# A change to a kernel

A Trainium2 kernel in raw Bass. Each change is traced through the code before it is run; then its result is given, and at the end why.

## The inputs

The reference program's inputs, by name, type and shape:

~~~text
x: float32 [12500, 64]
src: int32 [212500]
dst: int32 [212500]
edge_attr_64: float32 [212500, 64]
edge_type_8: int32 [212500]
L0_gnn_W1: float32 [64, 128]
L0_gnn_b1: float32 [128]
L0_gnn_gamma: float32 [128]
L0_gnn_bn_beta: float32 [128]
L0_gnn_W2: float32 [128, 64]
L0_gnn_b2: float32 [64]
L0_gnn_scale: float32 [1]
L1_gnn_W: float32 [64, 128]
L1_gnn_b: float32 [64]
L2_gnn_W: float32 [64, 64]
L2_gnn_c: float32 [1]
L3_gnn_conv_weights: float32 [8, 4, 64, 16]
L3_gnn_attn_l: float32 [8, 4, 16]
L3_gnn_attn_r: float32 [8, 4, 16]
L3_gnn_h_bias: float32 [64]
~~~

## The kernel

This version passes the check below. Parts that the changes do not touch are left out, as marked.

~~~python
from contextlib import ExitStack
import concourse.bass as bass
from concourse import mybir
F32 = mybir.dt.float32
BF16 = mybir.dt.bfloat16
I32 = mybir.dt.int32
ALU = mybir.AluOpType
ACT = mybir.ActivationFunctionType
AX = mybir.AxisListType.X
N, E, D, H = 12500, 212500, 64, 128
RELS, HEADS, DH = 8, 4, 16
P = 128
NP, NB = 125, 100
TILES = 4
W = P * TILES
SLOTS = 4
# ... lines 17 to 22 left out
STARTS = PER // P
# ... lines 24 to 30 left out
BLOCKS = -(-N // P)
# ... lines 32 to 47 left out
HOT = STREAMS * BLOCKS
HALVES = 2
# ... lines 50 to 58 left out
def build(nc, x, src, dst, edge_attr, edge_type, w0a, b0a, gamma, beta, w0b, b0b, scale0,
          w1, b1, w2, c2, w3, al3, ar3, b3, out):
    with ExitStack() as whole:
# ... lines 62 to 75 left out
        tail = dram("tail", (W, D), F32)
# ... lines 77 to 90 left out
        ident = sb("ident", [P, P], F32)
# ... lines 92 to 99 left out
        X = sb("X", [NP, NB, D], F32)
        Hn = sb("Hn", [NP, NB, D], F32)
        T = sb("T", [NP, NB, D], F32)
# ... lines 103 to 126 left out
        def edge_rows(a, c):
            return a[bass.ds(c * W, W), :].rearrange("(p k) f -> p k f", k=TILES)
# ... lines 129 to 142 left out
            def step(ins):
                count[0] += 1
                ins.then_inc(sem, 1)
                eng.wait_ge(sem, count[0])
# ... lines 147 to 150 left out
        def layernorm_relu(dve, step, small, xin, hout, var_ready, std_ready, k=1, at=slice(0, NB)):
            v = nc.vector
            m, r, xa, ha, ta = small[:, 0, at], small[:, 1, at], xin[:, at, :], hout[:, at, :], T[:, at, :]
# ... lines 154 to 161 left out
        with nc.cleanup_on_exit(), ExitStack() as ctx:
# ... lines 163 to 194 left out
            ps_hist = ctx.enter_context(nc.psum_tensor("ps_hist", [NP, 512], F32))
# ... lines 196 to 199 left out
            with nc.Block() as block:
                @block.sync
                def _(sp):
# ... lines 203 to 209 left out
                    for p0, p1 in ((0, EVEN), (EVEN, NP)):
                        sp.dma_start(X[p0:p1, :, :], nodes(x)[p0:p1]).then_inc(got_x, 16)
# ... lines 212 to 220 left out
                def _(pe):
                    pe.wait_ge(listed, 1)
                    for j in range(STARTS):
                        mm = nc.tensor.matmul(ps_hist[:, 0:NB], hot_p[:, j, :], hot_b[:, j, :], start=j == 0, stop=j == STARTS - 1)
                    mm.then_inc(counted, 1)
# ... lines 226 to 228 left out
                def _(act):
                    act.wait_ge(padded, 6)
                    act.dma_start(tail[TAIL:W, :].rearrange("(a r) f -> a (r f)", r=TILES),
                                  zeros[0:(W - TAIL) // TILES, 0:TILES * D]).then_inc(cleared, 16)
                    act.dma_start(tail[0:TAIL, :], edge_attr[FULL * W:E, :]).then_inc(cleared, 16)
# ... lines 234 to 238 left out
                def _(pool):
# ... lines 240 to 246 left out
                    pool.memset(ident[:, :], 0.0).then_inc(mask_step, 1)
                    pool.memset(above_f[:, :], 1.0).then_inc(mask_step, 1)
                    pool.wait_ge(mask_step, 2)
                    pool.affine_select(out=ident[:, :], in_=ident[:, :], compare_op=ALU.not_equal, fill=1.0,
# ... lines 251 to 271 left out
                def _(dve):
# ... lines 273 to 322 left out
                    step(v.tensor_copy(ident_b[:, :], ident[:, :]))
# ... lines 324 to 331 left out
        idx_all = sb("idx_all", [P, HALVES, STEPS, TILES], I32)
        with nc.cleanup_on_exit(), ExitStack() as ctx:
            node_i = sb("node_i", [NP, NB], I32, ctx)
            node_f = sb("node_f", [NP, NB], F32, ctx)
            rows_p = sb("rows_p", [P, NB, P], F32, ctx)
            rows_g = rows_p[0:NP, :, :]
            upto = sb("upto", [NP, NB], F32, ctx)
            before = sb("before", [NP, NB], F32, ctx)
            small = sb("small0", [NP, 2, NB], F32, ctx)
            gathered = counter("gathered0 gathered1 gathered2 gathered3", ctx)
            named, ran, prev_in, prev_out, normed, put, upto_ready, var_ready, std_ready = counter(
                "named ran prev_in prev_out normed put upto_ready var_ready std_ready", ctx)
            upto_d = dram("upto_d", (N + 1,), F32)
            zero1 = sb("zero1", [1, 1], F32, ctx)
            far_row = sb("far_row", [NP, NB], F32, ctx)
            crossing = sb("crossing", [NP, 2, NB], F32, ctx)
            cross_p = sb("cross_p", [NP, 2], F32, ctx)
            ones_c = sb("ones_c", [NP, 1], F32, ctx)
            ps_cross = ctx.enter_context(nc.psum_tensor("ps_cross", [1, 512], F32))
            cross_in, cross_out = counter("cross_in cross_out", ctx)
            consts, got_idx = counter("consts got_idx_all", ctx)
            with nc.Block() as block:
                @block.tensor
                def _(pe):
                    pe.wait_ge(cross_in, 1)
                    nc.tensor.matmul(ps_cross[:, 0:2], ones_c[:, :], cross_p[:, :], start=True, stop=True).then_inc(cross_out, 1)
                @block.scalar
                def _(act):
                    act.wait_ge(consts, 1)
                    layernorm_std(act, small, eps5[:, :], var_ready, std_ready)
                @block.sync
                def _(sp):
                    load_indices(sp, src_g, got_idx)
                    sp.wait_ge(normed, 1)
                    sp.dma_start(nodes(table0), Hn[:, :, :]).then_inc(put, 16)
                    sp.wait_ge(upto_ready, 1)
                    sp.dma_start(upto_d[1:N + 1].rearrange("(p b) -> p b", p=NP), upto[:, :]).then_inc(prev_out, 16)
                    sp.dma_start(upto_d[0:1].rearrange("(a b) -> a b", a=1), zero1[:, :]).then_inc(prev_out, 16)
                    sp.wait_ge(prev_out, 32)
                    sp.dma_start(before[:, :], upto_d[0:N].rearrange("(p b) -> p b", p=NP)).then_inc(prev_in, 16)
                    sp.wait_ge(put, 16)
                    sp.wait_ge(prev_in, 16)
                    sp.wait_ge(got_idx, 16 * HALVES * IDX_PIECES)
                @block.gpsimd
                def _(pool):
                    pool.memset(eps5[:, :], 1e-5).then_inc(consts, 1)
                    pool.wait_ge(consts, 1)
                    pool.iota(node_i[:, :], pattern=[[1, NB]], base=0, channel_multiplier=NB).then_inc(named, 1)
                    pool.iota(first_row[:, :], pattern=[[2, NB]], base=EP - 2 * N, channel_multiplier=2 * NB).then_inc(named, 1)
                    for b in range(NB):
                        pool.indirect_dma_start(out=rows_p[:, b, :], out_offset=None,
                                                in_=dst_i.rearrange("(r n) -> r n", n=P),
                                                in_offset=bass.IndirectOffsetOnAxis(ap=row_i[:, b:b + 1], axis=0)).then_inc(gathered[b * 4 // NB], 16)
                    for q in range(4):
                        pool.wait_ge(gathered[q], 16 * NB // 4)
                @block.vector
                def _(dve):
# ... lines 389 to 394 stand in the diff
                    step(v.tensor_scalar(far_row[:, :], node_f[:, :], float(EP), None, ALU.add))
                    layernorm_relu(dve, step, small, X, Hn, var_ready, std_ready)
                    dve.sem_inc(normed, 1)
                    step(v.memset(last_edge[:, :], 0))
                    for q in range(4):
                        at = slice(q * NB // 4, (q + 1) * NB // 4)
                        dve.wait_ge(gathered[q], 16 * NB // 4)
                        step(v.tensor_tensor(rows_g[:, at, :], rows_g[:, at, :],
                                             node_f[:, at][:, :, None].broadcast_to([NP, NB // 4, P]), ALU.is_le))
                        step(v.reduce_sum(upto[:, at], rows_g[:, at, :], AX))
                    step(v.tensor_copy(node_f[:, :], row_i[0:NP, :]))
                    step(v.scalar_tensor_tensor(upto[:, :], node_f[:, :], float(P), upto[:, :], ALU.mult, ALU.add))
                    dve.sem_inc(upto_ready, 1)
                    step(v.tensor_scalar(last_edge[0:NP, :], upto[:, :], -1.0, 0.0, ALU.add, ALU.max))
                    dve.wait_ge(prev_in, 16)
                    over = node_f
                    step(v.tensor_scalar(crossing[:, 0, :], before[:, :], float(HALF), None, ALU.is_lt))
                    step(v.tensor_scalar(crossing[:, 1, :], upto[:, :], float(HALF), None, ALU.is_gt))
                    step(v.tensor_tensor(over[:, :], crossing[:, 0, :], crossing[:, 1, :], ALU.mult))
                    step(v.scalar_tensor_tensor(crossing[:, 0, :], upto[:, :], -float(EP), over[:, :], ALU.add, ALU.mult))
                    step(v.tensor_tensor(crossing[:, 1, :], before[:, :], over[:, :], ALU.mult))
                    step(v.reduce_sum(cross_p[:, :], crossing[:, :, :], AX))
                    dve.sem_inc(cross_in, 1)
                    step(v.tensor_tensor(far_row[:, :], far_row[:, :], before[:, :], ALU.subtract))
                    step(v.tensor_tensor(over[:, :], upto[:, :], before[:, :], ALU.is_le))
                    step(v.tensor_tensor(far_row[:, :], far_row[:, :], over[:, :], ALU.mult))
                    step(v.tensor_tensor(far_row[:, :], far_row[:, :], before[:, :], ALU.add))
                    step(v.tensor_scalar(over[:, :], far_row[:, :], float(HALF), None, ALU.is_ge))
                    step(v.scalar_tensor_tensor(far_row[:, :], over[:, :], 0.5 - HALF, far_row[:, :], ALU.mult, ALU.add))
                    step(v.tensor_scalar(first_row[0:NP, :], far_row[:, :], float(HALVES), None, ALU.mult))
                    dve.wait_ge(cross_out, 1)
                    step(v.tensor_scalar(cross_i[:, 0:1], ps_cross[:, 0:1], float(EP - 1), None, ALU.add))
                    step(v.tensor_copy(cross_i[:, 1:2], ps_cross[:, 1:2]))
                    step(v.tensor_tensor(before[:, :], upto[:, :], before[:, :], ALU.subtract))
                    step(v.tensor_scalar(has_edge[:, :], before[:, :], 1.0, None, ALU.min))
                    step(v.tensor_scalar(before[:, :], before[:, :], 1.0, None, ALU.max))
                    step(v.reciprocal(inv_deg[:, :], before[:, :]))
        sorting = ExitStack()
        keeping = ExitStack()
        TALL = -(-NT // P)
        lists = sb("lists", [P, max(PARTS * SORTED, TALL * P)], F32, keeping)
        in_runs = lists[:, 0:PARTS * SORTED].rearrange("p (g n) -> p g n", g=PARTS)
        recs = lists[:, 0:TALL * P].rearrange("p (q n) -> p q n", n=P)
        base = sb("base", [P, PARTS, BLOCKS], F32, sorting)
        counts = ExitStack()
        count_b = sb("count_b", [P, 2, HOT], BF16, counts)
        def steps(eng, n, *stages):
            deep = -(-(max(lag for lag, _ in stages) + SLOTS) // SLOTS) * SLOTS
            def peeled(those):
                for s in those:
                    for lag, stage in stages:
                        if 0 <= s - lag < n:
                            stage(s - lag, (s - lag) % SLOTS, (s - lag) // SLOTS)
            peeled(range(deep))
            turns = (n - deep) // SLOTS
            with eng.Fori(0, turns) as i:
                for j in range(SLOTS):
                    for lag, stage in stages:
                        c = deep + j - lag
                        stage(i * SLOTS + c, c % SLOTS, i + c // SLOTS)
            peeled(range(deep + turns * SLOTS, n + deep))
        def slot_free(eng, sem, c, each=1, ago=2):
            if not (isinstance(c, int) and c < ago):
                eng.wait_ge(sem, c * each + (1 - ago) * each)
        def written_out(n, *stages):
            for s in range(n + max(lag for lag, _ in stages)):
                for lag, stage in stages:
                    if 0 <= s - lag < n:
                        stage(s - lag, (s - lag) % SLOTS, (s - lag) // SLOTS)
        def softmax_edges(layer):
            rel = layer == 3
            GW = D + HEADS if rel else D
            LATER = 1 if rel else 0
            SCORES = 2
            with nc.cleanup_on_exit(), ExitStack() as ctx:
                def psum(name, shape):
                    return ctx.enter_context(nc.psum_tensor(f"{name}_{layer}", shape, F32))
                def buf(name, shape, dt=F32):
                    return sb(f"{name}_{layer}", shape, dt, ctx)
                def sem(name):
                    return nc.alloc_semaphore(name=f"{name}_{layer}")
                part_b = buf("part_b", [P, SLOTS, W], BF16)
                rows = buf("rows", [P, SLOTS, TILES, HALVES * GW])
                if rel:
                    v_e = buf("v_e", [P, SLOTS, TILES, HALVES * REL_HEADS])
                    wide = buf("wide", [P, 2, TILES, HALVES * D])
                    marks = buf("marks", [HALVES * REL_HEADS, SLOTS, W, 2], BF16)
# ... lines 482 to 488 stand in the diff
                ex = buf("ex", [P, W])
                weighted = buf("weighted", [P, W])
                sums = buf("sums", [P, 2, 2, W])
                out_e = buf("out_e", [P, SLOTS, HALVES, TILES, 2 * D])
                state_b = buf("state_b", [D, 3])
                apart = buf("apart", [D, 3])
                joined = buf("joined", [D, 2])
                if not rel:
                    hot = buf("hot", [P, 2, 2, STREAMS, BLOCKS], BF16)
                    ps_count = psum("ps_count", [P, 2, W])
                    ps_bins = psum("ps_bins", [P, W])[:, 0:BLOCKS]
                    binned, counted, noted = (sem(n) for n in "binned counted noted".split())
                ps_score = psum("ps_score", [P, SCORES, W])
                ps_ex = psum("ps_ex", [P, W])
                ps_out = psum("ps_out", [P, 2, W])
                if rel:
                    ps_mult = psum("ps_mult", [P, 2, W])
                    ps_v = psum("ps_v", [HALVES * REL_HEADS, W])
                got_mask, got_edge, got_rows, put, put_top = ([sem(f"{n}{b}") for b in range(SLOTS)] for n in (
                    "got_mask", "got_edge", "got_rows", "put", "put_top"))
                seeded, v_turned, v_spread, v_kept, v_own, widened, turned, masked, moved, bent, carried, topped, lowered, diffed, exped, \
                    weighed, summed, back, copied, issue, pe_turn, got_b, parted, powered, merged, m_step, put_cross = (
                        sem(n) for n in (
                            "seeded v_turned v_spread v_kept v_own widened turned masked moved bent carried topped lowered diffed exped "
                            "weighed summed back copied issue pe_turn got_b parted powered merged m_step put_cross").split())
                scan_out = scan3 if rel else scan0
                ROWS = 16 * HALVES * TILES
                rows_read = turned
                END = (STEPS - 1) % 2
                with nc.Block() as block:
                    @block.sync
                    def _(sp):
                        if rel:
                            first = sp.value_load(cross_i[0:1, 1:2], min_val=0, max_val=HALF - 1)
                            sp.dma_start(v_last[REL_HEADS:2 * REL_HEADS, :],
                                         at_first[bass.ds(first * HALVES, 1), :].rearrange("a f -> f a"),
                                         allow_slow_non_contiguous=True).then_inc(seeded, 16)
                        def load(c, b, r):
                            if rel:
                                slot_free(sp, v_own, c, ago=SLOTS)
                                sp.dma_start(v_e[:, b, :, :], at_first[bass.ds(c * (W * HALVES), W * HALVES), :].rearrange(
                                    "(p k h) f -> p k (h f)", p=P, k=TILES)).then_inc(got_edge[b], 16)
                                for h in range(HALVES):
                                    sp.dma_start(marks[h * REL_HEADS:(h + 1) * REL_HEADS, b, :, :],
                                                 mark_row(c + h * STEPS)).then_inc(got_edge[b], 16)
# ... lines 534 to 541 stand in the diff
                            for h in range(HALVES):
                                sp.dma_start(part_b[h * D:(h + 1) * D, b, :],
                                             row(part, c + h * STEPS).broadcast_to([D, W])).then_inc(got_mask[b], 16)
                        written_out(STEPS, (1, load))
                        for b in range(SLOTS):
                            sp.wait_ge(put[b], 32 * (STEPS // SLOTS))
                            sp.wait_ge(put_top[b], 16 * (STEPS // SLOTS))
                        last_b = sp.value_load(cross_i[0:1, 0:1], min_val=HALF, max_val=EP - 1)
                        sp.dma_start(state_b[:, 0:1], max_b[:, bass.ds(last_b - HALF, 1)],
                                     allow_slow_non_contiguous=True).then_inc(got_b, 16)
                        for j in range(2):
                            sp.dma_start(state_b[:, 1 + j:2 + j],
                                         scan_out[bass.ds(last_b, 1), j * D:(j + 1) * D].rearrange("a f -> f a"),
                                         allow_slow_non_contiguous=True).then_inc(got_b, 16)
                        sp.wait_ge(merged, 1)
                        for j in range(2):
                            sp.dma_start(scan_out[bass.ds(last_b, 1), j * D:(j + 1) * D].rearrange("a f -> f a"),
                                         joined[:, j:j + 1], allow_slow_non_contiguous=True).then_inc(put_cross, 16)
                        sp.wait_ge(put_cross, 32)
                    @block.gpsimd
                    def _(pool):
                        for c in range(STEPS):
                            b = c % SLOTS
                            slot_free(pool, rows_read, c, ago=SLOTS)
                            for k in range(TILES):
                                for h in range(HALVES):
                                    pool.indirect_dma_start(
                                        out=rows[:, b, k, h * GW:(h + 1) * GW], out_offset=None,
                                        in_=table3s.rearrange("n (q f) -> (n q) f", f=HEADS) if rel else table0,
                                        in_offset=bass.IndirectOffsetOnAxis(ap=idx_all[:, h, c, k:k + 1], axis=0)) \
                                        .then_inc(got_rows[b], 16)
                    @block.vector
                    def _(dve):
                        v = nc.vector
                        v.memset(top[:, 1, W:W + 1], NEG).then_inc(seeded, 1)
                        v.memset(sums[:, 1, :, W - 1:W], 0.0).then_inc(seeded, 1)
                        if rel:
                            v.memset(v_last[0:REL_HEADS, :], 0.0).then_inc(seeded, 1)
                        else:
                            v.tensor_copy(ps_bins, bins[:, :]).then_inc(seeded, 1)
                        dve.wait_ge(seeded, 19 if rel else 3)
                        def put_in_bins(c, b, r):
                            slot_free(dve, counted, c)
                            v.tensor_tensor(hot[:, b % 2, :, :, :].rearrange("p t j b -> p (t j) b"),
                                            ps_bins[:, None, :].broadcast_to([P, 2 * STREAMS, BLOCKS]),
                                            cat[:, :, bass.ds(c + BLOCKS, 1)].broadcast_to([P, PARTS, BLOCKS]),
                                            ALU.is_equal).then_inc(binned, 1)
                        def own_values(c, b, r):
                            dve.wait_ge(got_edge[b], r * 48 + 48)
                            dve.wait_ge(v_turned, c + 1)
                            slot_free(dve, v_kept, c, ago=1)
                            v.tensor_tensor_scan(out=ps_v[:, :], data0=marks[:, b, :, 0], data1=ps_v[:, :],
                                                 initial=v_last[:, :], op0=ALU.mult, op1=ALU.add).then_inc(v_spread, 1)
                            dve.wait_ge(v_spread, c + 1)
                            v.tensor_copy(v_last[:, :], ps_v[:, W - 1:W]).then_inc(v_kept, 1)
                            slot_free(dve, turned, c)
                            v.scalar_tensor_tensor(own_v[:, b % 2, :], marks[:, b, :, 1], rel_of[:, :], ps_v[:, :],
                                                   ALU.is_equal, ALU.mult).then_inc(v_own, 1)
                        def maxima(c, b, r):
                            q = b % 2
                            dve.wait_ge(moved, c + 1)
                            if rel:
                                v.scalar_tensor_tensor(ps_score[:, c % SCORES, :], ps_score[:, c % SCORES, :], 0.2, score_c[:, :],
# ... lines 605 to 614 left out
                            v.tensor_tensor_scan(out=top[:, q, 1:W + 1], data0=part_b[:, b, :], data1=ps_score[:, c % SCORES, :],
                                                 initial=top[:, 1 - q, W:W + 1], op0=ALU.add, op1=ALU.max).then_inc(topped, 1)
                            dve.wait_ge(topped, c + 1)
                            dve.wait_ge(carried, c + 1)
                            slot_free(dve, summed, c, ago=1)
                            v.tensor_tensor(ps_ex[:, :], ps_score[:, c % SCORES, :], top[:, q, 0:W], ALU.subtract).then_inc(lowered, 1)
                            v.tensor_tensor(ex[:, :], ps_score[:, c % SCORES, :], top[:, q, 1:W + 1], ALU.subtract)
                            dve.wait_ge(lowered, c + 1)
                            v.scalar_tensor_tensor(ps_ex[:, :], part_b[:, b, :], -1.0, ps_ex[:, :], ALU.mult, ALU.max).then_inc(diffed, 1)
                        def segment_sums(c, b, r):
                            q = b % 2
                            dve.wait_ge(exped, c + 1)
                            slot_free(dve, summed, c, ago=1)
                            v.tensor_tensor(weighted[:, :], ex[:, :], ps_mult[:, q, :] if rel else ps_score[:, c % SCORES, :],
                                            ALU.mult).then_inc(weighed, 1)
                            slot_free(dve, back, c)
                            v.tensor_tensor_scan(out=sums[:, q, 0, :], data0=ps_ex[:, :], data1=ex[:, :],
                                                 initial=sums[:, 1 - q, 0, W - 1:W], op0=ALU.mult, op1=ALU.add)
                            dve.wait_ge(weighed, c + 1)
                            v.tensor_tensor_scan(out=sums[:, q, 1, :], data0=ps_ex[:, :], data1=weighted[:, :],
                                                 initial=sums[:, 1 - q, 1, W - 1:W], op0=ALU.mult, op1=ALU.add).then_inc(summed, 1)
                        if rel:
                            written_out(STEPS, (0, own_values), (3, segment_sums), (2, maxima))
                        else:
                            written_out(STEPS, (0, put_in_bins), (2, segment_sums), (1, maxima))
                        step = stepper(dve, m_step)
                        top_a = top[0:D, END, W:W + 1]
                        dve.wait_ge(summed, STEPS)
                        dve.wait_ge(got_b, 48)
                        step(v.tensor_tensor(apart[:, 2:3], top_a, state_b[:, 0:1], ALU.max))
                        step(v.tensor_tensor(apart[:, 0:1], top_a, apart[:, 2:3], ALU.subtract))
                        step(v.tensor_tensor(apart[:, 1:2], state_b[:, 0:1], apart[:, 2:3], ALU.subtract))
                        dve.sem_inc(parted, 1)
                        dve.wait_ge(powered, 1)
                        for j in range(2):
                            step(v.tensor_tensor(joined[:, j:j + 1], sums[0:D, END, j, W - 1:W], apart[:, 0:1], ALU.mult))
                            step(v.scalar_tensor_tensor(joined[:, j:j + 1], state_b[:, 1 + j:2 + j], apart[:, 1:2],
                                                        joined[:, j:j + 1], ALU.mult, ALU.add))
                        dve.sem_inc(merged, 1)
                        if not rel:
                            dve.wait_ge(counted, STEPS)
                            v.tensor_copy(count_b[:, :, :], ps_count[:, :, 0:HOT]).then_inc(noted, 1)
                            dve.wait_ge(noted, 1)
                    @block.tensor
                    def _(pe):
                        def count(c, b, r):
                            pe.wait_ge(binned, c + 1)
                            pe.sem_inc(pe_turn, 1)
                            for t in range(2):
                                mm = nc.tensor.matmul(ps_count[:, t, 0:HOT], ident_b[:, :],
                                                      hot[:, b % 2, t, :, :].rearrange("p j b -> p (j b)"),
                                                      start=isinstance(c, int) and c == 0,
                                                      stop=isinstance(c, int) and c == STEPS - 1)
                            mm.then_inc(counted, 1)
                        def to_columns(c, b, r):
                            pe.wait_ge(got_edge[b], r * 32 + 32)
                            slot_free(pe, weighed, c, ago=SCORES)
                            pe.wait_ge(got_rows[b], r * ROWS + ROWS)
# ... lines 673 to 681 stand in the diff
                            slot_free(pe, v_kept, c, ago=1)
                            slot_free(pe, v_own, c, ago=1)
                            pe.sem_inc(pe_turn, 1)
                            for k in range(TILES):
                                mm = nc.tensor.transpose(ps_v[:, k::TILES], v_e[:, b, k, :], ident[:, :])
                            mm.then_inc(v_turned, 1)
                        def score_columns(c, b, r):
                            pe.wait_ge(v_own, c + 1)
                            slot_free(pe, diffed, c)
                            nc.tensor.matmul(ps_score[:, c % SCORES, :], head_of[:, :], own_v[:, b % 2, :], start=True, stop=False)
                            pe.wait_ge(widened, c + 1)
                            for k in range(TILES):
                                nc.tensor.matmul(ps_score[:, c % SCORES, k::TILES], wide[:, b % 2, k, :], ident[:, :],
                                                 start=False, stop=k == TILES - 1)
                            slot_free(pe, weighed, c)
                            for k in range(TILES):
                                mm = nc.tensor.transpose(ps_mult[:, b % 2, k::TILES], rows[:, b, k, HEADS:HEADS + 2 * D], ident[:, :])
                            mm.then_inc(turned, 1)
                        def to_rows(c, b, r):
                            pe.wait_ge(summed, c + 1)
                            slot_free(pe, copied, c, ago=1)
                            for j in range(2):
                                for k in range(TILES):
                                    mm = nc.tensor.transpose(ps_out[:, j, k * P:(k + 1) * P], sums[:, b % 2, j, k::TILES],
                                                             ident[:, :])
                            mm.then_inc(back, 1)
                        if rel:
                            written_out(STEPS, (0, v_columns), (1, score_columns), (3, to_rows))
                        else:
                            written_out(STEPS, (0, to_columns), (1, count), (2, to_rows))
                    @block.scalar
                    def _(act):
                        a = nc.scalar
                        def widen(c, b, r):
                            act.wait_ge(got_rows[b], r * ROWS + ROWS)
                            slot_free(act, turned, c)
                            for h, at in ((0, 0), (1, HEADS + 2 * D)):
                                ins = a.activation(
                                    wide[:, b % 2, :, h * D:(h + 1) * D].rearrange("p k (n d) -> p k n d", d=DH),
                                    rows[:, b, :, at:at + HEADS][:, :, :, None].broadcast_to([P, TILES, HEADS, DH]), ACT.Copy)
                            ins.then_inc(widened, 1)
                        def move(c, b, r):
                            act.wait_ge(turned, c + 1)
                            if rel:
                                slot_free(act, bent, c, ago=1)
                                a.activation(score_c[:, :], ps_score[:, c % SCORES, :], ACT.Copy).then_inc(moved, 1)
                            else:
                                a.activation(ps_score[:, c % SCORES, :], ps_score[:, c % SCORES, :], ACT.Relu).then_inc(moved, 1)
                        def exps(c, b, r):
                            act.wait_ge(diffed, c + 1)
                            a.activation(ex[:, :], ex[:, :], ACT.Exp)
                            a.activation(ps_ex[:, :], ps_ex[:, :], ACT.Exp, scale=-1.0).then_inc(exped, 1)
                            act.dma_start(max_b[:, bass.ds(c * W, W)], top[D:P, b % 2, 1:W + 1]).then_inc(put_top[b], 16)
                        def copy_out(c, b, r):
                            act.wait_ge(back, c + 1)
                            slot_free(act, put[b], r, each=32, ago=1)
# ... lines 738 to 741 left out
                        def store(c, b, r):
                            act.wait_ge(copied, c + 1)
                            act.sem_inc(issue, 1)
                            for h in range(HALVES):
                                act.dma_start(edge_rows(scan_out, c + h * STEPS), out_e[:, b, h, :, :]).then_inc(put[b], 16)
# ... lines 747 to 752 left out
        def mean_edges():
            with nc.cleanup_on_exit(), ExitStack() as ctx:
                def buf(name, shape, dt=F32):
                    return sb(f"m_{name}", shape, dt, ctx)
# ... lines 757 to 807 left out
                with nc.Block() as block:
                    @block.sync
                    def _(sp):
# ... lines 811 to 816 left out
                        def store(c, b, r):
                            sp.wait_ge(copied, c + 1)
                            sp.sem_inc(issue, 1)
                            for h in range(HALVES):
                                sp.dma_start(edge_rows(scan1, c + h * STEPS), out_e[:, b, h, :, :]).then_inc(put[b], 16)
# ... lines 822 to 845 left out
                    def _(pe):
                        def to_columns(c, b, r):
                            pe.wait_ge(got_rows[b], r * ROWS + ROWS)
                            slot_free(pe, summed, c)
                            for k in range(TILES):
                                mm = nc.tensor.transpose(ps_rows[:, b % 2, k::TILES], rows[:, b, k, :], ident[:, :])
                            mm.then_inc(turned, 1)
                        def to_rows(c, b, r):
                            pe.wait_ge(summed, c + 1)
                            slot_free(pe, copied, c)
                            for k in range(TILES):
                                mm = nc.tensor.transpose(ps_out[:, b % 2, k * P:(k + 1) * P], sums[:, b % 2, k::TILES], ident[:, :])
                            mm.then_inc(back, 1)
# ... lines 859 to 926 left out
                            def step(ins):
                                count[0] += 1
                                ins.then_inc(split, 1)
                                dve.wait_ge(split, g * 5 + count[0])
# ... lines 931 to 963 left out
        def hyperbolic_edges(c_col, inv_sqrt_c):
            with nc.cleanup_on_exit(), ExitStack() as ctx:
                def buf(name, shape, dt=F32):
                    return sb(f"h_{name}", shape, dt, ctx)
# ... lines 968 to 999 left out
                HB = BT // 2
# ... lines 1001 to 1004 left out
                with nc.Block() as block:
# ... lines 1006 to 1032 left out
                    def _(pe):
                        for t in range(2):
                            if t:
                                pe.wait_ge(split, 1)
                            for q in range(8 * t, min(8 * t + 8, TALL)):
                                n = min(P, NT - q * P)
                                mm = nc.tensor.transpose(ps_hot[:, q % 8 // 4, q % 4 * P:q % 4 * P + n], recs[0:n, q, :], ident[0:n, 0:n])
                            mm.then_inc(upright, 1)
                        pe.wait_ge(split, 2)
                        def add_up(c, b, r):
# ... lines 1043 to 1045 left out
                            for k in range(BT):
                                mm = nc.tensor.matmul(ps_sum[:, k // HB, (k % HB) * ACC2:(k % HB + 1) * ACC2], hot[:, b, k, :],
                                                      rows_d[:, b, k, D + 1:ROW2], start=True, stop=True)
                            mm.then_inc(multiplied, 1)
                        def turn_hot(c, b, r):
# ... lines 1051 to 1053 left out
                            for k in range(BT):
                                mm = nc.tensor.transpose(ps_hot[:, k // HB, (k % HB) * P:(k % HB + 1) * P], hot[:, b, k, :], ident[:, :])
                            mm.then_inc(turned, 1)
                        def expand(c, b, r):
# ... lines 1058 to 1061 left out
                            for k in range(BT):
                                mm = nc.tensor.matmul(ps_src[:, k // HB, (k % HB) * (D + 1):(k % HB + 1) * (D + 1)],
                                                      hot_t[:, b % 2, k * P:(k + 1) * P], near[:, b, k, :], start=True, stop=True)
                            mm.then_inc(expanded, 1)
# ... lines 1066 to 1105 left out
                            def step(ins):
                                count[0] += 1
                                assert count[0] <= length
                                ins.then_inc(sem, 1)
                                dve.wait_ge(sem, c * length + count[0])
# ... lines 1111 to 1185 left out
        GROUP = 4
# ... lines 1187 to 1199 left out
        class Linear:
            def __init__(self, ctx, name, K, M, banks_of=None, tall=None):
# ... lines 1202 to 1208 left out
                else:
                    self.ps_t = ctx.enter_context(nc.psum_tensor(f"{name}_ps_t", [K, 2, 512], F32))
                    self.ps_y = ctx.enter_context(nc.psum_tensor(f"{name}_ps_y", [NP, 2, 2 if self.wide else 1, 512], F32))
# ... lines 1212 to 1214 left out
            def pe(self, pe, rows, weights, lo=0, hi=None, ring=NB):
                hi = hi or self.n
                for g in range(lo, hi + 1):
                    if g < hi:
                        if g >= 2:
                            pe.wait_ge(self.moved, g - 1)
                        for k in range(self.per):
                            mm = nc.tensor.transpose(self.ps_t[:, g % 2, k * NP:(k + 1) * NP], rows[:, (g * self.per + k) % ring, :],
                                                     ident[0:NP, 0:NP])
                        mm.then_inc(self.turned, 1)
                    if g > lo:
# ... lines 1226 to 1229 left out
                        for k in range(self.per):
                            if self.wide:
                                for half in range(2):
                                    mm = nc.tensor.matmul(self.ps_y[:, h % 2, half, 0:self.M // 2], self.rows_t[:, h % 2, k, :],
                                                          weights[:, half * self.M // 2:(half + 1) * self.M // 2],
                                                          start=True, stop=True)
                            else:
                                mm = nc.tensor.matmul(self.ps_y[:, h % 2, 0, k * self.M:(k + 1) * self.M],
                                                      self.rows_t[:, h % 2, k, :], weights, start=True, stop=True)
                        mm.then_inc(self.multiplied, 1)
# ... lines 1240 to 1254 left out
        def finish_softmax():
            with nc.cleanup_on_exit(), ExitStack() as ctx:
# ... lines 1257 to 1268 left out
                ps_t = ctx.enter_context(nc.psum_tensor("n0_ps_t", [D, 2, 512], F32))
                ps_y = ctx.enter_context(nc.psum_tensor("n0_ps_y", [H, 2, 512], F32))
                ps_z = ctx.enter_context(nc.psum_tensor("n0_ps_z", [NP, 2, 512], F32))
# ... lines 1272 to 1314 left out
                with nc.Block() as block:
# ... lines 1316 to 1350 left out
                    def _(dve):
# ... lines 1352 to 1357 left out
                        last = BLOCKS - 1
# ... lines 1359 to 1366 left out
                        step(v.tensor_tensor(begin[:, 1:PARTS, :], begin[:, 1:PARTS, :],
                                             upto[:, 0:PARTS - 1, last:BLOCKS].broadcast_to([P, PARTS - 1, BLOCKS]), ALU.subtract))
# ... lines 1369 to 1382 left out
                        step(v.tensor_tensor(shift_r[:, :, 1:BLOCKS], goal[:, :, 1:BLOCKS], goal[:, :, 0:last], ALU.subtract))
                        dve.wait_ge(named, 5)
                        step(v.tensor_tensor(shift_r[:, :, BLOCKS:BLOCKS + 1], trash_no[:, :, None], goal[:, :, last:BLOCKS], ALU.subtract))
                        step(v.tensor_scalar(floor[:, :, 0:BLOCKS], begin[:, :, :], 1.0 / RUN, None, ALU.mult))
                        step(v.tensor_tensor(floor[:, :, BLOCKS:BLOCKS + 1], begin[:, :, last:BLOCKS], padded[:, :, last:BLOCKS], ALU.add))
# ... lines 1388 to 1412 left out
                        for q in range(FIFTHS):
                            at = piece(q)
                            count = at.stop - at.start
                            den, msg, t = G[:, at, 0:D], G[:, at, D:P], T[:, at, :]
                            wide = [NP, count, D]
                            step(v.tensor_tensor(X[:, at, :], X[:, at, :], b2row[:, None, :].broadcast_to(wide), ALU.add))
# ... lines 1419 to 1452 left out
                        for g, (z0, z1, q) in enumerate(zgroups):
                            dve.wait_ge(z_ready, g + 1)
                            v.tensor_tensor(X[:, z0:z1, :], X[:, z0:z1, :],
                                            ps_z[:, g % 2, 0:(z1 - z0) * D].rearrange("p (b f) -> p b f", f=D), ALU.add) \
                                .then_inc(z_taken, 1)
                            if z1 == piece(q).stop:
                                dve.wait_ge(z_taken, g + 1)
                                layernorm_relu(dve, step, small, X, Hn, var_ready, std_ready, q + 1, piece(q))
                                dve.sem_inc(normed, 1)
                    @block.tensor
                    def _(pe):
                        for t in range(2):
                            nc.tensor.matmul(ps_before[:, t, 0:HOT], above_b[:, :], count_b[:, t, :], start=True, stop=True)
                            mm = nc.tensor.matmul(ps_y[:, t, 0:HOT], ones_p[:, :], count_b[:, t, :], start=True, stop=True)
                        mm.then_inc(prefixed, 1)
                        pe.wait_ge(got_w, 16 * 7)
                        for g in range(GROUPS + 1):
                            if g < GROUPS:
# ... lines 1471 to 1474 left out
                                for k in range(GROUP):
                                    mm = nc.tensor.transpose(ps_t[:, g % 2, k * NP:(k + 1) * NP], T[:, g * GROUP + k, :],
                                                             ident[0:NP, 0:NP])
                                mm.then_inc(turned, 1)
# ... lines 1479 to 1485 left out
                        for g, (z0, z1, q) in enumerate(zgroups):
# ... lines 1487 to 1489 left out
                            for z in range(z0, z1):
                                mm = nc.tensor.matmul(ps_z[:, g % 2, (z - z0) * D:(z - z0 + 1) * D],
                                                      Y[:, z * NP:(z + 1) * NP], w_b[:, :], start=True, stop=True)
                            mm.then_inc(z_ready, 1)
                    @block.scalar
                    def _(act):
                        a = nc.scalar
                        for q in range(FIFTHS):
                            a.activation(T[:, piece(q), :], Hn[:, piece(q), :], ACT.Square).then_inc(h_squared, 1)
# ... lines 1499 to 1526 left out
        def atanh_over(dve, step, sem_in, sem_out, k, y, norm, s, out_f, at=slice(0, NB)):
# ... lines 1528 to 1550 left out
        def norms(dve, step, src_rows, out_n, sem_in, sem_out, k, at=slice(0, NB)):
            step(nc.vector.tensor_tensor(T[:, at, :], src_rows, src_rows, ALU.mult))
            step(nc.vector.reduce_sum(out_n, T[:, at, :], AX))
# ... lines 1554 to 1561 left out
        def finish_mean():
            with nc.cleanup_on_exit(), ExitStack() as ctx:
# ... lines 1564 to 1585 left out
                with nc.Block() as block:
# ... lines 1587 to 1617 left out
                    def _(pe):
                        pe.wait_ge(got_w, 64)
                        nc.tensor.transpose(ps_w, w_rows[:, :], ident[0:D, 0:D]).then_inc(w_turned, 1)
# ... lines 1621 to 1679 left out
                    def _(dve):
# ... lines 1681 to 1688 left out
                        step(v.tensor_tensor(X[:, :, :], X[:, :, :], b_row[:, None, :].broadcast_to([NP, NB, D]), ALU.add))
# ... lines 1690 to 1696 left out
                        for q in range(FIFTHS):
                            at, here = fifth(q), fifth(q % TURNS)
                            lin1.take(dve, lambda g, y: v.tensor_tensor(
                                X[:, g * GROUP:(g + 1) * GROUP, :], X[:, g * GROUP:(g + 1) * GROUP, :],
                                y[:, 0, 0:GROUP * D].rearrange("p (b f) -> p b f", f=D), ALU.add), q * EACH, (q + 1) * EACH)
                            dve.wait_ge(lin1.taken, (q + 1) * EACH)
                            layernorm_relu(dve, step, s, X, Hn, var_ready, std_ready, q + 1, at)
# ... lines 1704 to 1723 left out
                        for h, at in enumerate(halves):
# ... lines 1725 to 1737 left out
                            step(v.tensor_tensor(T[:, at, :], q, q, ALU.mult))
                            step(v.reduce_sum(f1, T[:, at, :], AX))
# ... lines 1740 to 1751 left out
        def finish_hyperbolic():
            with nc.cleanup_on_exit(), ExitStack() as ctx:
# ... lines 1754 to 1775 left out
                with nc.Block() as block:
# ... lines 1777 to 1824 left out
                    def _(act):
                        a = nc.scalar
                        def power(q):
                            act.wait_ge(ask_exp, q + 1)
                            a.activation(T[:, quarter(q), :], T[:, quarter(q), :], ACT.Exp).then_inc(exped, 1)
# ... lines 1830 to 1860 left out
                    def _(dve):
# ... lines 1862 to 1871 left out
                        for q in range(QUARTERS):
                            at = quarter(q)
                            dve.wait_ge(got_acc[q], 32)
                            z, t, A = Hn[:, at, :], T[:, at, :], acc[:, at, :]
# ... lines 1876 to 1894 left out
                            step(v.tensor_tensor(X[:, at, :], X[:, at, :], z, ALU.add))
                            layernorm_relu(dve, step, s, X, Hn, var_ready, std_ready, q + 1, at)
                            dve.sem_inc(h_ready, 1)
        def finish_relational():
            with nc.cleanup_on_exit(), ExitStack() as ctx:
# ... lines 1900 to 1904 left out
                with nc.Block() as block:
                    @block.sync
                    def _(sp):
                        sp.dma_start(b_row[:, :], spread_row(b3, NP)).then_inc(got_w, 16)
                        for q in range(FIFTHS):
                            sp.wait_ge(done, q + 1)
                            sp.dma_start(nodes(out)[:, fifth(q), :], X[:, fifth(q), :]).then_inc(put, 16)
# ... lines 1912 to 1918 left out
                    def _(dve):
# ... lines 1920 to 1922 left out
                        step(v.tensor_tensor(X[:, :, :], X[:, :, :], b_row[:, None, :].broadcast_to([NP, NB, D]), ALU.add))
                        for q in range(FIFTHS):
# ... lines 1925 to 1931 left out
                            step(v.tensor_tensor(X[:, at, :], X[:, at, :], msg, ALU.add))
# ... lines 1933 to 1961 left out
~~~

## The check

Each version is built for the chip and then run in the instruction-level simulator with its race detector on. The run must end, and the outputs must be finite and agree with the reference within bounds. A version can fail by a data race, a semaphore race, a deadlock, NaN or inf, wrong values, a read of memory that it has not written, or a refusal by the build. The simulator fills memory that was never written with NaN and refuses most reads of bytes that still belong to an earlier tile. The race detector takes semaphore waits and drains, with what follows from them, as order. Queue order serves between TensorE's matmuls and transposes, except in the row-tile case below; on another engine it does not order a compute instruction's write after an earlier compute instruction's read, whatever the distance. It also counts as data races, when nothing orders them, two engines on one PSUM bank and 32-partition quadrant, reads included; two matmuls from different row tiles of one tiling mode into one bank and quadrant; and two Pool instructions in which different Q7 cores both read or both write the same 16 partitions, the cores being counted from each operand's start partition. A wait on an engine's compute instruction covers its earlier compute instructions. Most reads of SBUF or PSUM bytes last written under another tensor's name are refused, padding included.

## Change 1, to the kernel above

~~~diff
--- before.py
+++ after.py
@@ -389,6 +389,7 @@
                     v = nc.vector
                     step = stepper(dve, ran)
                     step(v.memset(zero1[:, :], 0.0))
+                    step(v.bn_stats(T[:, 0, 0:6], X[:, 0, :]))
                     dve.wait_ge(named, 2)
                     step(v.memset(ones_c[:, :], 1.0))
                     step(v.tensor_copy(node_f[:, :], node_i[:, :]))
@@ -482,7 +483,7 @@
                     v_last = buf("v_last", [HALVES * REL_HEADS, 1])
                     own_v = buf("own_v", [HALVES * REL_HEADS, 2, W])
                 else:
-                    attr = buf("attr", [P, SLOTS, HALVES, TILES, D])
+                    attr = buf("attr", [P, SLOTS, TILES, HALVES * D])
                 if rel:
                     score_c = buf("score_c", [P, W])
                 top = buf("top", [P, 2, W + 1])
@@ -534,8 +535,8 @@
                             else:
                                 slot_free(sp, rows_read, c, ago=SLOTS)
                                 last = isinstance(c, int) and c == STEPS - 1
-                                sp.dma_start(attr[:, b, 0, :, :], edge_rows(edge_attr, c)).then_inc(got_edge[b], 16)
-                                sp.dma_start(attr[:, b, 1, :, :], edge_rows(tail, 0) if last else
+                                sp.dma_start(attr[:, b, :, 0:D], edge_rows(edge_attr, c)).then_inc(got_edge[b], 16)
+                                sp.dma_start(attr[:, b, :, D:2 * D], edge_rows(tail, 0) if last else
                                              edge_rows(edge_attr, c + STEPS)).then_inc(got_edge[b], 16)
                             slot_free(sp, diffed, c, ago=SLOTS)
                             sp.sem_inc(issue, 1)
@@ -673,9 +674,8 @@
                             pe.sem_inc(pe_turn, 1)
                             for k in range(TILES):
                                 nc.tensor.matmul(ps_score[:, c % SCORES, k::TILES], rows[:, b, k, :], ident[:, :], start=True, stop=False)
-                                for h in range(HALVES):
-                                    mm = nc.tensor.matmul(ps_score[h * D:(h + 1) * D, c % SCORES, k::TILES], attr[:, b, h, k, :],
-                                                          ident[:, :], start=False, stop=True)
+                                mm = nc.tensor.matmul(ps_score[:, c % SCORES, k::TILES], attr[:, b, k, :], ident[:, :],
+                                                      start=False, stop=True)
                             mm.then_inc(turned, 1)
                         def v_columns(c, b, r):
                             pe.wait_ge(got_edge[b], r * 48 + 48)
~~~

### Trace

1. The diff, in order.
 - Block 2, Vector: adds `step(v.bn_stats(T[:, 0, 0:6], X[:, 0, :]))` before `dve.wait_ge(named, 2)`. It touches T, X and the semaphore `ran`.
 - `attr` goes from `[P, SLOTS, HALVES, TILES, D]` to `[P, SLOTS, TILES, HALVES * D]`, F32.
 - The SP loads now fill `attr[:, b, :, 0:D]` and `attr[:, b, :, D:2 * D]`, on `got_edge[b]`.
 - `to_columns`: two 64-partition matmuls per k become one of 128 partitions, into `ps_score`; `turned` is unchanged.

2. bn_stats operands. Input is 125 partitions by 64 F32 from SBUF, output 125 by 6 F32 in SBUF: the six values of one statistics group. Both operands start at partition 0, and there is one tensor input, so the two-input quadrant hang does not arise. GpSimd and PSUM are not involved.

3. Has X been written and landed at this point? `sp.dma_start(X[p0:p1, :, :], nodes(x)[p0:p1]).then_inc(got_x, 16)` sits in the first block. In block 2 the Vector lines before `layernorm_relu(dve, step, small, X, Hn, ...)` are memsets, `wait_ge(named, 2)`, a copy and a scalar op. `named` counts two iotas, which say nothing of X. No wait on `got_x` is printed there, so the order for X comes from before block 2. The layernorm's own first lines and the first block's waits are left out. The new read has the same name and falls after the same block boundary.

4. T at column 0. Does some reader still want it, or does another engine write it? Block 2's SP uses Hn, upto, before, zero1 and the index loads; Pool uses eps5, node_i, first_row and rows_p; PE uses ones_c and cross_p; ACT calls `layernorm_std` with `small` and `eps5`. None names T. The next user is `ta = T[:, at, :]` inside the layernorm, with `at` covering all 100 columns, on the same Vector engine. The six scratch values would matter only if that helper read `ta` before writing it, and its body is left out; its signature takes no input in T, since the data are passed as `xin`.

5. Neighbours and the `ran` count. `step` increments by one and waits for the new total: memset zero1 gives 1, bn_stats 2, memset ones_c 3. The Python counter moves along with it. No other engine is shown waiting on `ran`; the handoffs use `normed`, `upto_ready` and `cross_in`. The wait inside `step` also orders the bn_stats write before any later Vector write to T, so the write-after-write closes.

6. `attr` size: 4*2*4*64 = 2048 elements before, 4*4*128 = 2048 after, 8192 bytes per partition either way. There is no space change.

7. Load shapes. `edge_rows` yields [128, 4, 64]; `attr[:, b, :, 0:D]` is [128, 4, 64] with row step 128. Half 0 takes columns 0..63 and half 1 takes 64..127, in 256-byte runs with no shared byte. The partition comes only from dim 0. For the last c, `edge_rows(tail, 0)` has the same shape. Do the two unordered DMAs overlap? Their bytes interleave but are disjoint, as with the gathers into `rows[:, b, k, h * GW:(h + 1) * GW]`.

8. Semaphores. Two loads still give 32 per slot turn: c=0, r=0 waits 32; c=4 waits 64; c=9 (slot 1, r=2) waits 96. Reuse of slot 0 at c=4 needs `slot_free(sp, rows_read, 4, ago=SLOTS)`, which is turned >= 4-3 = 1, that is, step 0's last matmul. PE matmuls complete in order, so that increment on k=3's new matmul covers every earlier `attr` read.

9. Matmul values. lhsT `attr[:, b, k, :]` is [128, 128] and `ident` [128, 128]; the output [128, 128] goes to columns k, k+4, ..., k+508 of one 2 KiB bank. Row h*64+f receives feature f of half h, which the former pair placed at partitions `h * D:(h + 1) * D`. For layer 0, GW = D, so `rows[:, b, k, :]` is also 128 wide. The sum is the same.

10. Written bits. k=0: `start=True` clears the bank on all four quadrants and sets the bits of columns 0::4; the attr matmul then adds. k=1 clears again, but columns 0::4 are already complete and their data stay, as the Trainium skill says of `first_mm` clearing bits only. Its own columns are set before its addition. k=3 ends likewise. One full row tile is used throughout, so no row-tile clash arises.

11. Other engines on the bank. ACT's `move` waits `turned >= c+1`; PE waits `weighed` with ago=2 before rewriting bank c%2. Both waits remain. The partition footprint as a whole was 128 already.

12. Weighing. No fault follows from printed lines. The riskiest new access is bn_stats reading X and overwriting T[:, 0, 0:6]; it is closed by the following `layernorm_relu(..., X, Hn, ...)`, which needs X without any further printed wait and takes T as scratch. The version is expected to pass.

Verdict before the run: it passes the check (chance of passing: 93 in 100).

### Result

The version passed the check.

## Why change 1 passed

A near version was refused by the build:

~~~text
AssertionError: matmul: the stationary operand (lhsT) lowers to [[2048, 128], [256, 2], [1, 64]], which must be a [K, M] pattern with exactly one free dimension (got 3 dims including the partition dim); slice or rearrange lhsT so its free dims merge (the compiler back end: "RHS AP can only have one free dimension")
  line 659, in softmax_edges: @block.tensor
  line 711, in _: written_out(STEPS, (0, to_columns), (1, count), (2, to_rows))
  line 464, in written_out: stage(s - lag, (s - lag) % SLOTS, (s - lag) // SLOTS)
  line 677, in to_columns: mm = nc.tensor.matmul(ps_score[:, c % SCORES, k::TILES], attr[:, b, :, k, :],
~~~

From that version to this one:

~~~diff
--- before.py
+++ after.py
@@ -484,5 +484,5 @@
                     own_v = buf("own_v", [HALVES * REL_HEADS, 2, W])
                 else:
-                    attr = buf("attr", [P, SLOTS, HALVES, TILES, D])
+                    attr = buf("attr", [P, SLOTS, TILES, HALVES * D])
                 if rel:
                     score_c = buf("score_c", [P, W])
@@ -536,6 +536,6 @@
                                 slot_free(sp, rows_read, c, ago=SLOTS)
                                 last = isinstance(c, int) and c == STEPS - 1
-                                sp.dma_start(attr[:, b, 0, :, :], edge_rows(edge_attr, c)).then_inc(got_edge[b], 16)
-                                sp.dma_start(attr[:, b, 1, :, :], edge_rows(tail, 0) if last else
+                                sp.dma_start(attr[:, b, :, 0:D], edge_rows(edge_attr, c)).then_inc(got_edge[b], 16)
+                                sp.dma_start(attr[:, b, :, D:2 * D], edge_rows(tail, 0) if last else
                                              edge_rows(edge_attr, c + STEPS)).then_inc(got_edge[b], 16)
                             slot_free(sp, diffed, c, ago=SLOTS)
@@ -675,6 +675,6 @@
                             for k in range(TILES):
                                 nc.tensor.matmul(ps_score[:, c % SCORES, k::TILES], rows[:, b, k, :], ident[:, :], start=True, stop=False)
-                                mm = nc.tensor.matmul(ps_score[:, c % SCORES, k::TILES], attr[:, b, :, k, :],
-                                                      ident[:, :], start=False, stop=True)
+                                mm = nc.tensor.matmul(ps_score[:, c % SCORES, k::TILES], attr[:, b, k, :], ident[:, :],
+                                                      start=False, stop=True)
                             mm.then_inc(turned, 1)
                         def v_columns(c, b, r):
~~~

The easiest place to break is the stationary operand of the merged matmul. It must cover both halves of one tile, 128 columns, with exactly one free dimension. The near version kept `attr` as `[P, SLOTS, HALVES, TILES, D]` and passed `attr[:, b, :, k, :]`. There the half step is TILES*D = 256 while the inner run is 64, so the operand lowered to `[[2048, 128], [256, 2], [1, 64]]`. The two free dimensions cannot merge, and the build refused it. That rule comes from the message.

Here `attr` is `[P, SLOTS, TILES, HALVES * D]`, so `attr[:, b, k, :]` is one run of 128 elements. The loads move with it: `attr[:, b, :, 0:D]` and `attr[:, b, :, D:2 * D]` put the halves side by side, and output rows 0..63 and 64..127 receive what the two former matmuls gave them. Both loads still add 16 to `got_edge[b]`, which meets `r * 32 + 32`.

In PSUM, the `start=True` matmul for each k clears written-bits, not data, so columns finished for an earlier k survive, as the PSUM page states. The matmul that follows adds to its own columns.

The added `bn_stats` writes six values of T per partition, and its `step` wait orders them before later Vector work. That X is ready and T is free there rests partly on left-out lines; the pass supports both in the simulator.

The trace in hindsight. The forecast was right. Step 9 decided it: it takes `attr[:, b, k, :]` as [128, 128] and maps row h*64+f to feature f of half h. It did not ask whether the free dimensions form one pattern, which is the point the near build failed on. Steps 7, 8 and 10 close the loads, the slot reuse and the written-bits. Steps 3, 4 and 12 rest on left-out lines, namely the earlier wait for X and the body of `layernorm_relu`; the pass settles both doubts for the simulator, not for a chip.

To carry over. When per-half matmuls are merged into one, write out the step and count of each free dimension of the stationary slice. They must merge into one, and the loads that fill the buffer must follow the new layout.
